# A change to a kernel

A Trainium2 kernel in Tile. Each change is traced through the code before it is run; then its result is given, and at the end why.

## The inputs

From the reference program:

~~~python
kernel_name = 'mk_seq_postln_d1_jaxref_r4_a786d5'
_drawn_inputs = setup_inputs
def setup_inputs(seed: int=0):
    np.random.seed(seed)
    _w = jnp.asarray
    def _L0_attn_setup():
        import jax, jax.numpy as jnp
        import numpy as np
        B, N, E, H = (2, 512, 256, 16)
        D = E // H
        LN_EPS = 1e-05
        key = jax.random.key(seed)
        k1, k2 = jax.random.split(key)
        x = jax.random.normal(k1, (B, N, E), dtype=jnp.float32)
        gamma = jnp.ones((E,), dtype=jnp.float32)
        beta = jnp.zeros((E,), dtype=jnp.float32)
        w_qkv = jax.random.normal(k2, (3 * E, E), dtype=jnp.float32) * E ** (-0.5)
        return {'x': x, 'gamma': gamma, 'beta': beta, 'w_qkv': w_qkv}
    _L0_attn_in = _L0_attn_setup()
    def _L0_ffn_setup():
        import jax, jax.numpy as jnp
        import numpy as np
        D_IN, D_HID = (256, 1024)
        def _ternary(key, shape):
            return jax.random.randint(key, shape, -1, 2).astype(jnp.float32)
        def _tlin(x, w, s):
            return jnp.einsum('bsi,oi->bso', x, w) * s
        key = jax.random.key(seed)
        ks = jax.random.split(key, 12)
        inv = lambda fan: 1.0 / np.sqrt(fan).astype(np.float32)
        return {'x': jax.random.normal(ks[0], (4, 512, D_IN), dtype=jnp.float32), 'w1_w': _ternary(ks[1], (D_HID, D_IN)), 'w1_s': jax.random.uniform(ks[2], (D_HID,), dtype=jnp.float32) * inv(D_IN), 'w2_w': _ternary(ks[3], (D_HID, D_IN)), 'w2_s': jax.random.uniform(ks[4], (D_HID,), dtype=jnp.float32) * inv(D_IN), 'h1_w': _ternary(ks[5], (D_HID, D_HID)), 'h1_s': jax.random.uniform(ks[6], (D_HID,), dtype=jnp.float32) * inv(D_HID), 'h2_w': _ternary(ks[7], (D_HID, D_HID)), 'h2_s': jax.random.uniform(ks[8], (D_HID,), dtype=jnp.float32) * inv(D_HID), 'w3_w': _ternary(ks[9], (D_IN, D_HID)), 'w3_s': jax.random.uniform(ks[10], (D_IN,), dtype=jnp.float32) * inv(D_HID)}
    _L0_ffn_in = _L0_ffn_setup()
    _d = {'L0_attn_x': _L0_attn_in['x'], 'L0_attn_gamma': _L0_attn_in['gamma'], 'L0_attn_beta': _L0_attn_in['beta'], 'L0_attn_w_qkv': _L0_attn_in['w_qkv'], 'L0_ffn_w1_w': _L0_ffn_in['w1_w'], 'L0_ffn_w1_s': _L0_ffn_in['w1_s'], 'L0_ffn_w2_w': _L0_ffn_in['w2_w'], 'L0_ffn_w2_s': _L0_ffn_in['w2_s'], 'L0_ffn_h1_w': _L0_ffn_in['h1_w'], 'L0_ffn_h1_s': _L0_ffn_in['h1_s'], 'L0_ffn_h2_w': _L0_ffn_in['h2_w'], 'L0_ffn_h2_s': _L0_ffn_in['h2_s'], 'L0_ffn_w3_w': _L0_ffn_in['w3_w'], 'L0_ffn_w3_s': _L0_ffn_in['w3_s']}
    _x0 = _d['L0_attn_x']
    _d['L0_attn_x'] = jax.random.normal(jax.random.fold_in(jax.random.key(seed), 1), (1, 4096, 256), dtype=_x0.dtype)
    del _x0
    return _d
def setup_inputs(seed=0):
    import zlib
    import numpy as np
    out = dict(_drawn_inputs(seed))
    spreads = {'L0_attn_gamma': (1.0, 0.2), 'L0_attn_beta': (0.0, 0.1)}
    factors = {'L0_ffn_w1_w': 8.0,
     'L0_ffn_w1_s': 8.0,
     'L0_ffn_w2_w': 8.0,
     'L0_ffn_w2_s': 8.0,
     'L0_ffn_h1_w': 8.0,
     'L0_ffn_h1_s': 8.0,
     'L0_ffn_h2_w': 8.0,
     'L0_ffn_h2_s': 8.0,
     'L0_ffn_w3_w': 8.0,
     'L0_ffn_w3_s': 8.0}
    for name, (base, spread) in spreads.items():
        noise = np.random.default_rng([zlib.crc32(name.encode()), seed]).standard_normal(out[name].shape)
        drawn = base * np.exp(spread * noise) if base else spread * noise
        out[name] = jnp.asarray(drawn.astype(out[name].dtype))
    for name, factor in factors.items():
        out[name] = (out[name] * factor).astype(out[name].dtype)
    return out
~~~

## The kernel

This version passes the check below. Parts that the changes do not touch are left out, as marked.

~~~python
from contextlib import ExitStack, contextmanager
import concourse.bass as bass
import concourse.tile as tile
from concourse import mybir
from concourse.masks import make_identity
F32 = mybir.dt.float32
FR = mybir.dt.float32r
AF = mybir.ActivationFunctionType
ALU = mybir.AluOpType
AX = mybir.AxisListType
PSUM = bass.MemoryType.PSUM
DRAM = bass.MemoryType.DRAM
N, E, H, D = 4096, 256, 16, 16
HID = 1024
HALF = 512
# ... lines 16 to 21 stand in the diff
QB = 4
EXTRA = 5.0
HOLD = 5
# ... lines 25 to 32 stand in the diff
TRANSPOSE = 0.14
BLOCK = 84.0
NEG = -3e38
WEIGHTS = (("w1T", 2, HID), ("w2T", 2, HID), ("h1T", 8, HID), ("h2T", 8, HID), ("w3T", 8, E))
def tokens(ap):
    return ap.rearrange("(t p) e -> p t e", p=P)
class Layer:
    def __init__(self, tc, a):
        self.tc, self.nc, self.a = tc, tc.nc, a
# ... lines 42 to 51 stand in the diff
        block = self.nc.cur_bb.bb
        start = len(block.instructions)
        yield
        last = {}
        for i in block.instructions[start:]:
            if i.engine in engines:
                if i.engine in last:
                    self.after(i, last[i.engine])
                last[i.engine] = i.name
    def chain(self, key):
        inst = self.nc.cur_bb.bb.instructions[-1]
# ... lines 63 to 68 stand in the diff
            dram = self.pool(ctx, "dram", space=DRAM)
            cst = self.pool(ctx, "cst")
            self.small = self.pool(ctx, "small", 4)
            self.qaug = [dram.tile([H, 48, B], F32, name=f"qaug{b}") for b in range(NB)]
            self.kaug = [dram.tile([H, KR, B], F32, name=f"kaug{b}") for b in range(NB)]
            self.vaug = [dram.tile([NQ, P, 4, 4, D + 1], F32, name=f"vaug{b}") for b in range(NB)]
            self.attn = [dram.tile([B, E], F32, name=f"attn{b}") for b in range(NB)]
            self.ident = cst.tile([P, P], F32, name="ident")
            make_identity(nc, self.ident)
            self.mhalf = cst.tile([P, 4], F32, name="mhalf")
            nc.gpsimd.memset(self.mhalf, -0.5)
            self.wbad = cst.tile([P, 22], F32, name="wbad")
            self.wseq = (
                [("glu", g, 0) for g in range(4)]
                + [(n, g, k) for n in ("h1T", "h2T") for g in range(4) for k in range(2)]
                + [("w3T", 0, k) for k in range(2)]
            )
            self.sc = {}
            for n in ("w1_s", "w2_s", "h1_s", "h2_s"):
                self.sc[n] = cst.tile([P, 8], F32, name=n)
            self.w1_half = cst.tile([P, 8], F32, name="w1_half")
            self.s3 = cst.tile([P, E], F32, name="s3")
            with ExitStack() as fctx, self.in_order(mybir.EngineType.PE):
                self.layer(fctx)
            bad = self.verdict(cst)
            with tc.If(bad > 0), ExitStack() as gctx:
                self.general(gctx)
    def scales(self):
        for n, t in self.sc.items():
            self.nc.sync.dma_start(t, self.a[n].rearrange("(c p) -> p c", p=P))
        self.nc.gpsimd.tensor_scalar(self.w1_half, self.sc["w1_s"], 0.5, None, ALU.mult)
        s3 = self.a["w3_s"].rearrange("(o f) -> o f", o=1)
        self.nc.sync.dma_start(self.s3, s3.broadcast_to([P, E]))
    def layernorm(self, dst, src):
        nc, small = self.nc, self.small
        mv = small.tile([P, 4, 2], F32, name="mv")
        for t in range(4):
            st = small.tile([P, 6], F32, name="st")
            nc.vector.bn_stats(st, src[:, t])
            nc.vector.bn_aggr(mv[:, t], st)
        ve = small.tile([P, 4], F32, name="ve")
        nc.gpsimd.tensor_scalar(ve, mv[:, :, 1], EPS, None, ALU.add)
        rs = small.tile([P, 4], F32, name="rs")
        nc.gpsimd.tensor_tensor(rs, ve, self.mhalf, ALU.pow)
        mr = small.tile([P, 4], F32, name="mr")
        nc.vector.scalar_tensor_tensor(mr, mv[:, :, 0], -1.0, rs, ALU.mult, ALU.mult)
# ... lines 115 to 121 stand in the diff
            xb = wk.tile([P, 4, E], F32, name="xb")
            nc.sync.dma_start(xb, tokens(a["x"][b * B : (b + 1) * B]))
            self.layernorm(xb, xb)
            return xb
# ... lines 126 to 132 stand in the diff
                    xn[:, c], tp, AF.Identity, bias=bet[:, c : c + 1], scale=gam[:, c : c + 1]
                )
                yield 4 * TRANSPOSE, True
            xh = wk.tile([P, 2, B], FR, name="xh")
            nc.vector.tensor_copy(xh, xn)
            xl = wk.tile([P, 2, B], FR, name="xl")
            nc.vector.tensor_tensor(xl, xn, xh.bitcast(F32), ALU.subtract)
            parts[b] = xh, xl
        w = one.tile([P, 2, 3 * E], F32, name="wqkv")
# ... lines 142 to 146 left out
        parts = {}
        with self.tc.high_priority():
            xb = norm(0)
            yield from front(0, xb)
        xb = norm(1)
        wh = one.tile([P, 2, 3 * E], FR, name="wh")
        nc.vector.tensor_copy(wh, w)
        wl = one.tile([P, 2, 3 * E], FR, name="wl")
# ... lines 155 to 157 left out
        vst = [one.tile([P, NQ, 4, 4, D + 1], F32, name=f"vst{i}") for i in range(2)]
        for v in vst:
            nc.gpsimd.memset(v, 1.0)
        for b in range(NB):
# ... lines 162 to 173 stand in the diff
                nc.vector.tensor_tensor(kl, kp, kh.bitcast(F32), ALU.subtract)
                for g, i in enumerate(order):
                    for T in range(2):
# ... lines 177 to 183 stand in the diff
                        yield from front(b + 1, xb)
# ... lines 185 to 203 stand in the diff
        ctx = actx
        one = self.pool(ctx, "a1")
        small = self.pool(ctx, "as", 3)
        mk = self.pool(ctx, "mk", 2)
        sk = self.pool(ctx, "sk", 2)
# ... lines 209 to 215 stand in the diff
        self.tail = False
        self.ahead = 0.0
        finished = set()
        queue = list(ORDER[:-1])
        slots = [None] * SLOTS
        turn = 0
        project = self.projections(pctx)
        def piece():
            nonlocal project, turn
            if project:
                for x in project:
                    return x
                project = None
                pctx.close()
                self.feed_pools(fctx)
            for _ in range(SLOTS):
                if not slots[turn] and queue and queue[0] in finished:
                    slots[turn] = self.feed(queue.pop(0), turn)
                if slots[turn]:
# ... lines 235 to 261 stand in the diff
        tri = one.tile([P, P], FR, name="tri")
        nc.vector.tensor_copy(tri, tri_f)
        opsum = ps.tile([P, B], F32, name="opsum")
        nc.vector.memset(opsum, 0.0)
        self.scales()
        steps = [(qb, qd) for qb in ORDER for qd in range(NQ)]
        order = {
            "m": [(qb, qd, kb) for qb, qd in steps for kb in range(qb + 1)],
            "s": [(qb, qd, kb) for qb, qd in steps for kb in [qb] + list(range(qb))],
        }
        loaded, tiles = {"m": 0, "s": 0}, {}
        def fetch(kind, key):
            seq = order[kind]
            j = seq.index(key)
            while loaded[kind] < min(j + 2, len(seq)) and seq[loaded[kind]][2] <= self.projected:
                qb, qd, kb = nxt = seq[loaded[kind]]
                kt = (mk if kind == "m" else sk).tile([P, 2, B], FR, name=kind + "k")
# ... lines 279 to 285 stand in the diff
                    vt = sk.tile([P, 4, 4, D + 1], F32, name="vk")
                    nc.sync.dma_start(
                        vt.rearrange("p t h d -> p (t h d)"), self.vaug[kb][qd].rearrange("p t h d -> p (t h d)")
                    )
                tiles[kind, nxt] = kt, vt
                loaded[kind] += 1
# ... lines 292 to 302 stand in the diff
            for kb in range(qb + 1):
                kt, _ = fetch("m", (qb, qd, kb))
# ... lines 305 to 366 stand in the diff
            for j in range(4):
                nc.tensor.matmul(
                    opsum[32 * j : 32 * j + D + 1, lo:], vt[:, t, j], pt[j // 2][:, j % 2, lo:],
                    start=first, stop=last,
                )
            if not last:
                return
# ... lines 374 to 380 stand in the diff
                rl = small.tile([P, 4, 4], F32, name="rl")
                nc.vector.reciprocal(rl, trv[:, :, :, D])
                ao = wk.tile([P, 4, 4, D], F32, name="ao")
                nc.vector.tensor_tensor(ao, trv[:, :, :, 0:D], rl.unsqueeze(3).to_broadcast([P, 4, 4, D]), ALU.mult)
                nc.sync.dma_start(
                    tokens(self.attn[qb][:, qd * 64 : (qd + 1) * 64]), ao.rearrange("p t j d -> p t (j d)")
# ... lines 387 to 412 stand in the diff
                extra = min(EXTRA, 0.8 * size[i])
                lead = size[i] + extra
                yield False
# ... lines 416 to 483 stand in the diff
        for _ in self.feed(ORDER[-1], 0):
            pass
    def feed_pools(self, ctx):
        self.fw = [self.pool(ctx, f"fw{i}", 3, side="right") for i in range(SLOTS)]
        self.fa = self.pool(ctx, "fa", 4, side="right")
        self.fk = self.pool(ctx, "fk", side="right")
        self.ft = self.pool(ctx, "ft", 2, side="right")
        self.wtiles = [[], []]
    def weights(self, slot, n):
        while len(self.wtiles[slot]) < min(n, len(self.wseq)):
            wt = self.fw[slot].tile([P, 4, 256], FR, name="wt")
            for dst, src in self.sources(len(self.wtiles[slot]), wt):
                self.nc.gpsimd.dma_start(dst, src)
            self.wtiles[slot].append(wt)
        return self.wtiles[slot]
    def start(self, b, slot):
        nc, fk = self.nc, self.fk
        x1 = fk.tile([P, 4, E], F32, name=f"x1{slot}")
        nc.sync.dma_start(x1, tokens(self.a["x"][b * B : (b + 1) * B]))
        at = fk.tile([P, 4, E], F32, name="at")
        nc.sync.dma_start(at, tokens(self.attn[b]))
        nc.gpsimd.tensor_tensor(at, x1, at, ALU.add)
        self.layernorm(x1, at)
        return x1
    def sources(self, j, wt):
        n, g, k = self.wseq[j]
        cols = slice(256 * g, 256 * (g + 1))
        view = lambda name: self.a[name].rearrange("(k p) c -> p k c", p=P)
        if n == "glu":
            return [(wt[:, 2 * i : 2 * i + 2], view(("w1T", "w2T")[i])[:, :, cols]) for i in range(2)]
        return [(wt, view(n)[:, 4 * k : 4 * k + 4, cols])]
    def inspect(self, j, wt):
        nc = self.nc
        raw = self.traw.tile([P, 4, 256], F32, name="raw")
        for dst, src in self.sources(j, raw):
            nc.sync.dma_start(dst, src)
        nc.vector.scalar_tensor_tensor(
            raw, raw, 1.0, wt.bitcast(F32), ALU.mult, ALU.not_equal, accum_out=self.wbad[:, j : j + 1]
        )
# ... lines 523 to 532 stand in the diff
        def pause(n):
            until = self.clock + n
            while self.clock < until and not self.tail:
                yield None, True
        def split(src, hi, lo):
            eng = nc.vector if self.tail else nc.gpsimd
            eng.tensor_copy(hi, src)
            eng.tensor_tensor(lo, src, hi.bitcast(F32), ALU.subtract)
        def pair(pool=None):
# ... lines 542 to 611 stand in the diff
                    self.chain("table")
                self.hold = HOLD
                self.ahead += HOLD / 2
                h = [pair(), pair()]
# ... lines 616 to 639 stand in the diff
        nc.gpsimd.tensor_tensor(ys, ys, x1, ALU.add)
        self.layernorm(ys, ys)
        nc.sync.dma_start(tokens(a["out"][b * B : (b + 1) * B]), ys)
    def general(self, ctx):
        nc, a, sc = self.nc, self.a, self.sc
        fk = self.fk = self.pool(ctx, "fkg")
        fw = self.pool(ctx, "fwg")
        hp = self.pool(ctx, "hpg", 16)
        tmp = self.pool(ctx, "tmpg", 3)
        ps = self.pool(ctx, "fpsg", 8, space=PSUM)
        w = []
        for name, kc, cols in WEIGHTS:
            w.append(fw.tile([P, kc, cols], F32, name=name))
            nc.sync.dma_start(w[-1], a[name].rearrange("(k p) c -> p k c", p=P))
        w1, w2, h1, h2, w3 = w
        bank = lambda: ps.tile([P, B], F32, name="bank")
        def product(wt, c, parts):
            out = bank()
            for k, v in enumerate(parts):
                nc.tensor.matmul(out, wt[:, k, c * P : (c + 1) * P], v, start=k == 0, stop=k == len(parts) - 1)
            return out
        for b in range(NB):
            x1 = self.start(b, 0)
            xt = fk.tile([P, 2, B], F32, name="xt")
            for c in range(2):
                tp = bank()
                for t in range(4):
                    nc.tensor.transpose(tp[:, t * P : (t + 1) * P], x1[:, t, c * P : (c + 1) * P], self.ident)
# ... lines 668 to 670 left out
            for c in range(8):
# ... lines 672 to 674 left out
                h.append(hp.tile([P, B], F32, name="h"))
                nc.vector.scalar_tensor_tensor(h[-1], s2, sc["w2_s"][:, c : c + 1], g, ALU.mult, ALU.mult)
            for wt, sn in ((h1, "h1_s"), (h2, "h2_s")):
                parts, h = h, []
                for c in range(8):
                    s = product(wt, c, parts)
                    h.append(hp.tile([P, B], F32, name="h"))
                    nc.scalar.activation(h[-1], s, AF.Gelu, scale=sc[sn][:, c : c + 1])
            ys = fk.tile([P, 4, E], F32, name="ys")
            for u in range(2):
                yp = bank().rearrange("p (t e) -> p t e", e=E)
# ... lines 686 to 695 left out
    def verdict(self, cst):
        nc = self.nc
        with ExitStack() as ctx:
            ps = self.pool(ctx, "vps", space=PSUM)
            bad = cst.tile([P, 1], F32, name="bad")
            nc.vector.tensor_reduce(bad, self.wbad, AX.X, ALU.add)
            one = cst.tile([P, 1], F32, name="one")
# ... lines 703 to 710 left out
def kernel(**inputs):
# ... lines 712 to 727 left out
    aps = {
        k[:-3]: nc.dram_tensor(k, v.shape, mybir.dt.from_np(v.dtype), kind="ExternalInput").ap()
        for k, v in arrays.items()
    }
    aps["out"] = nc.dram_tensor("out", (N, E), F32, kind="ExternalOutput").ap()
# ... lines 733 to 736 left out
~~~

## The check

Each version is built for the chip and then run in the instruction-level simulator with its race detector on. The run must end, and the outputs must be finite and agree with the reference within bounds. A version can fail by a data race, a semaphore race, a deadlock, NaN or inf, wrong values, a read of memory that it has not written, or a refusal by the build. The simulator fills memory that was never written with NaN and refuses most reads of bytes that still belong to an earlier tile. Tile gives a tile its slot at its first write; tiles of one tag take their slots in the order in which the code first writes them, while other ready work may be reordered; a deadlock over slots is found when the kernel is built. The race detector takes semaphore waits and drains, with what follows from them, as order. Queue order serves between TensorE's matmuls and transposes, except in the row-tile case below; on another engine it does not order a compute instruction's write after an earlier compute instruction's read, whatever the distance. It also counts as data races, when nothing orders them, two engines on one PSUM bank and 32-partition quadrant, reads included; two matmuls from different row tiles of one tiling mode into one bank and quadrant; and two Pool instructions in which different Q7 cores both read or both write the same 16 partitions, the cores being counted from each operand's start partition. A wait on an engine's compute instruction covers its earlier compute instructions. Most reads of SBUF or PSUM bytes last written under another tensor's name are refused, padding included.

## Change 1, to the kernel above

~~~diff
--- before.py
+++ after.py
@@ -16,6 +16,7 @@
 EPS = 1e-5
 P = 128
 B = 512
+KH = P // 2
 NB = N // B
 NQ = H // 4
 KR = 50
@@ -25,8 +26,9 @@
 BACK = 0.06
 PB = 7
 SLOTS = 2
-ROW = 3
-EARLY = 2.0
+LAG = 3
+MOST = 3
+SLACK = 2.0
 ORDER = (0, 1, 3, 4, 5, 6, 7, 2)
 FIRST = 2
 MM = 0.233
@@ -42,10 +44,9 @@
         self.last = {}
     def pool(self, ctx, name, bufs=1, **kw):
         return ctx.enter_context(self.tc.tile_pool(name=name, bufs=bufs, reuse_waits="tile", **kw))
-    def after(self, inst, name):
+    def after(self, inst, name, kind=mybir.DependencyClass.NoSync):
         self.tc.add_manual_dep(
-            inst, name, mybir.DependencyInfo(mybir.DependencyClass.NoSync, mybir.DependencyReason.DATA),
-            reason="in order",
+            inst, name, mybir.DependencyInfo(kind, mybir.DependencyReason.DATA), reason="in order"
         )
     @contextmanager
     def in_order(self, *engines):
@@ -63,6 +64,42 @@
         if key in self.last:
             self.after(inst, self.last[key])
         self.last[key] = inst.name
+    def duo(self):
+        return self.ps.tile([P, 2, B], F32, name="f", tag="f", bufs=4 if self.plain else 1)
+    def single(self):
+        if self.plain:
+            return self.duo()[:, 0]
+        return self.ps.tile([P, B], F32, name="s", tag="s", bufs=5)
+    def free(self):
+        while self.clock < self.taken and not self.plain:
+            yield None, True
+    def products2(self, outs, ops, cost, whole=False, again=False):
+        n = len(ops[0])
+        if self.plain or whole:
+            i = 0
+            for out, op in zip(outs, ops):
+                for j, (w, x) in enumerate(op):
+                    self.nc.tensor.matmul(out, w, x, start=j == 0, stop=j == n - 1)
+                    i += 1
+                    if i % 8 == 0 or i == 2 * n:
+                        yield cost * ((i - 1) % 8 + 1), True
+            return
+        for turn in range(2):
+            self.midway = turn == 1 or again
+            while (turn or again) and (self.guard is None or self.apart < 3):
+                yield None, True
+            for j in range(n):
+                for e in range(2):
+                    rows = slice(P // 2 * e, P // 2 * (e + 1))
+                    w, x = ops[e ^ turn][j]
+                    self.nc.tensor.matmul(
+                        outs[e ^ turn], w[rows], x[rows], start=turn == j == 0, stop=turn == 1 and j == n - 1
+                    )
+                    if (turn or again) and not j and not e:
+                        self.after(self.nc.cur_bb.bb.instructions[-1], self.guard, mybir.DependencyClass.Sync)
+                self.guard = None
+                self.midway = turn == 0 or j < n - 1
+                yield cost, j == n - 1
     def run(self):
         tc, nc, a = self.tc, self.nc, self.a
         with ExitStack() as ctx:
@@ -115,7 +152,7 @@
         for t in range(4):
             nc.scalar.activation(dst[:, t], src[:, t], AF.Identity, bias=mr[:, t : t + 1], scale=rs[:, t : t + 1])
     def projections(self, ctx):
-        nc, a, ps = self.nc, self.a, self.ps
+        nc, a = self.nc, self.a
         one = self.pool(ctx, "p1", side="right")
         wk = self.pool(ctx, "pw", 2, side="right")
         def norm(b):
@@ -126,7 +163,7 @@
         def front(b, xb):
             xn = wk.tile([P, 2, B], F32, name="xn", bufs=1)
             for c in range(2):
-                tp = ps.tile([P, B], F32, name="m", tag="m")
+                tp = self.single()
                 for t in range(4):
                     nc.tensor.transpose(tp[:, t * P : (t + 1) * P], xb[:, t, c * P : (c + 1) * P], self.ident)
                 nc.scalar.activation(
@@ -162,12 +199,14 @@
             xh, xl = parts.pop(b)
             prods = [(wh, xh, c) for c in range(2)] + [(wl, xh, c) for c in range(2)] + [(wh, xl, c) for c in range(2)]
             for off, dst, order in ((E, self.kaug, (0, 0, 1)), (0, self.qaug, (0, 1, 0))):
-                kp = ps.tile([P, 2, B], F32, name="s", tag="s", bufs=3)
-                for T in range(2):
-                    for n, (wp, xp, c) in enumerate(prods):
-                        nc.tensor.matmul(
-                            kp[:, T], wp[:, c, off + T * P : off + (T + 1) * P], xp[:, c], start=n == 0, stop=n == 5
-                        )
+                yield from self.free()
+                kp = self.duo()
+                yield from self.products2(
+                    [kp[:, T] for T in range(2)],
+                    [[(wp[:, c, off + T * P : off + (T + 1) * P], xp[:, c]) for wp, xp, c in prods] for T in range(2)],
+                    MM,
+                )
+                self.taken = self.clock + 4
                 kh = wk.tile([P, 2, B], FR, name="kh")
                 nc.scalar.copy(kh, kp)
                 kl = wk.tile([P, 2, B], FR, name="kl")
@@ -177,7 +216,6 @@
                         (nc.scalar if b == 0 and i == 0 else nc.sync).dma_start(
                             dst[b][8 * T : 8 * T + 8, 16 * g : 16 * g + 16, :], (kh, kl)[i][:, T].bitcast(F32)
                         )
-                yield 12 * MM, True
                 if dst is self.kaug:
                     nc.sync.dma_start(self.kaug[b][:, 48:KR, :], ones)
                     if b + 1 < NB:
@@ -185,19 +223,23 @@
                         if b + 2 < NB:
                             xb = norm(b + 2)
             v = vst[b % 2]
-            vps = ps.tile([P, 4, E], F32, name="s", tag="s", bufs=3)
-            for t in range(4):
-                for n, (wp, xp, c) in enumerate(prods):
-                    nc.tensor.matmul(
-                        vps[:, t], xp[:, c, t * P : (t + 1) * P], wp[:, c, 2 * E :], start=n == 0, stop=n == 5
-                    )
+            yield from self.free()
+            vps = self.duo().rearrange("p u (t e) -> p (u t) e", e=E)
+            for t in range(2):
+                yield from self.products2(
+                    [vps[:, u] for u in (t, t + 2)],
+                    [[(xp[:, c, u * P : (u + 1) * P], wp[:, c, 2 * E :]) for wp, xp, c in prods] for u in (t, t + 2)],
+                    MM / 2, again=t == 1,
+                )
+            self.taken = self.clock + 3
             for t in range(4):
                 nc.scalar.copy(v[:, :, t, :, 0:D], vps[:, t].rearrange("p (q h d) -> p q h d", q=NQ, d=D))
             nc.sync.dma_start(
                 self.vaug[b].rearrange("q p t h d -> p q (t h d)"), v.rearrange("p q t h d -> p q (t h d)")
             )
             self.projected = b
-            yield 12 * MM, True
+            if self.plain:
+                yield 0.0, True
     def layer(self, ctx):
         nc = self.nc
         actx, pctx, fctx = ExitStack(), ExitStack(), ctx
@@ -209,7 +251,13 @@
         qp = self.pool(ctx, "qp", QB)
         pp = self.pool(ctx, "pp", PB)
         wk = self.pool(ctx, "aw", 2)
-        ps = self.ps = self.pool(ctx, "aps", space=PSUM)
+        sctx = ExitStack()
+        self.ps = self.pool(sctx, "sps", space=PSUM)
+        self.plain = True
+        self.guard = None
+        self.apart = 0
+        self.midway = False
+        self.taken = 0
         self.projected = -1
         self.clock = 0
         self.hold = 0
@@ -235,27 +283,29 @@
                     x = next(slots[turn], None)
                     if x is None:
                         slots[turn] = None
-                    elif x[0] is not None:
+                    elif x[0] is not None or self.midway:
                         return x
                 turn = (turn + 1) % SLOTS
             return None, True
         while self.projected < FIRST - 1:
             piece()
-        half = P // 2
+        sctx.close()
+        ps = self.ps = self.pool(ctx, "aps", space=PSUM)
+        self.plain = False
         pick_f = wk.tile([P, 2, P], F32, name="ao")
         nc.gpsimd.memset(pick_f, 0.0)
         tri_f = wk.tile([P, P], F32, name="ao")
         nc.gpsimd.memset(tri_f, NEG)
         for e in range(2):
-            rows = slice(half * e, half * (e + 1))
+            rows = slice(KH * e, KH * (e + 1))
             for i in range(2):
                 nc.vector.tensor_copy(
-                    pick_f[rows, i, half * i : half * (i + 1)], self.ident[rows, half * e : half * (e + 1)]
+                    pick_f[rows, i, KH * i : KH * (i + 1)], self.ident[rows, KH * e : KH * (e + 1)]
                 )
-            nc.gpsimd.memset(tri_f[rows, 0:half], 0.0)
+            nc.gpsimd.memset(tri_f[rows, 0:KH], 0.0)
             nc.gpsimd.affine_select(
-                out=tri_f[rows, 0:half], in_=tri_f[rows, 0:half], compare_op=ALU.is_ge, fill=NEG, base=0,
-                pattern=[[-1, half]], channel_multiplier=1,
+                out=tri_f[rows, 0:KH], in_=tri_f[rows, 0:KH], compare_op=ALU.is_ge, fill=NEG, base=0,
+                pattern=[[-1, KH]], channel_multiplier=1,
             )
         pick = one.tile([P, 2, P], FR, name="pick")
         nc.vector.tensor_copy(pick, pick_f)
@@ -279,7 +329,7 @@
                 for e in range(2):
                     hs = slice(4 * qd + e, 4 * qd + 4, 2)
                     nc.sync.dma_start(
-                        kt[half * e : half * e + KR].bitcast(F32), self.kaug[kb][hs].rearrange("r p t -> p r t")
+                        kt[KH * e : KH * e + KR].bitcast(F32), self.kaug[kb][hs].rearrange("r p t -> p r t")
                     )
                 vt = None
                 if kind == "s":
@@ -292,11 +342,12 @@
             return tiles[kind, key]
         qtile = {}
         def row_max(qb, qd):
+            nonlocal wa
             qt = qtile[qb, qd] = qp.tile([P, 2, B], FR, name="qt")
             for e in range(2):
                 hs = slice(4 * qd + e, 4 * qd + 4, 2)
                 nc.sync.dma_start(
-                    qt[half * e : half * e + 48].bitcast(F32), self.qaug[qb][hs].rearrange("r p t -> p r t")
+                    qt[KH * e : KH * e + 48].bitcast(F32), self.qaug[qb][hs].rearrange("r p t -> p r t")
                 )
             mp = small.tile([P, 2, 2, 4, NB], F32, name="mp")
             nc.gpsimd.memset(mp, NEG)
@@ -305,62 +356,66 @@
                 for t in range(4):
                     k1 = (t + 1) * P if kb == qb else B
                     for r in range(2):
-                        m = ps.tile([P, 2, B], F32, name="s", tag="s", bufs=3)
-                        for e in range(2):
-                            rows = slice(half * e, half * e + 48)
-                            nc.tensor.matmul(
-                                m[:, e, :k1], qt[rows, r, t * P : (t + 1) * P], kt[rows, r, :k1],
-                                start=True, stop=kb != qb,
-                            )
-                        for i in range(2 if kb == qb else 0):
-                            for e in range(2):
-                                rows = slice(half * e, half * (e + 1))
-                                nc.tensor.matmul(
-                                    m[:, e, k1 - P + half * i : k1], pick[rows, i], tri[rows, : P - half * i],
-                                    start=False, stop=i == 1,
-                                )
-                        nc.vector.tensor_reduce(mp[:, r, :, t, kb], m[:, :, :k1], AX.X, ALU.max)
-                        yield k1 / (2 * B)
+                        def half(e, kb=kb, kt=kt, t=t, k1=k1, r=r):
+                            m = self.single()
+                            rows = slice(KH * e, KH * e + 48)
+                            whole = slice(KH * e, KH * (e + 1))
+                            todo = [(m[:, :k1], qt[rows, r, t * P : (t + 1) * P], kt[rows, r, :k1])]
+                            if kb == qb:
+                                todo += [(m[:, k1 - P + KH * i : k1], pick[whole, i], tri[whole, : P - KH * i]) for i in range(2)]
+                            def finish():
+                                x = nc.vector.tensor_reduce(mp[:, r, e, t, kb : kb + 1], m[:, :k1], AX.X, ALU.max)
+                                return x.ins.name
+                            return todo, finish
+                        yield half
+                        wa += k1 / (2 * B)
             mx = small.tile([P, 2, 2, 4], F32, name="mx")
             nc.vector.tensor_reduce(mx.rearrange("p e r t -> p r e t"), mp, AX.X, ALU.max)
             def rows():
-                tr = ps.tile([P, 2, B], F32, name="s", tag="s", bufs=3)[:, 0]
+                tr = self.single()
                 nc.tensor.transpose(tr[:16, :P], mx.rearrange("p e r t -> p (e r t)"), self.ident)
-                nm = small.tile([16, P], F32, name="nm")
+                nm = small.tile([16, P], F32, name="nm", bufs=2)
                 nc.scalar.mul(nm, tr[:16, :P], -1.0)
-                hl = small.tile([16, 2, P], FR, name="hl")
+                hl = small.tile([16, 2, P], FR, name="hl", bufs=2)
                 nc.scalar.mul(hl[:, 0], tr[:16, :P], -1.0)
                 nc.vector.tensor_tensor(hl[:, 1], nm, hl[:, 0].bitcast(F32), ALU.subtract)
                 for e in range(2):
                     for g in range(2):
-                        r0 = half * e + 48 + g
+                        r0 = KH * e + 48 + g
                         nc.sync.dma_start(
                             qt[r0 : r0 + 1].bitcast(F32).rearrange("o r (t q) -> o (r t) q", q=P),
                             hl[8 * e : 8 * e + 8, g].bitcast(F32),
                         )
-            late.append([2, rows])
-        def scores(qb, qd, kb, t):
+            late.append([self.clock + 5, rows])
+        def scores(qb, qd, kb, t, *ends_of):
             qt = qtile[qb, qd]
             kt, _ = fetch("s", (qb, qd, kb))
             lo = t * P if kb == qb else 0
-            pt = []
+            pt, done = [], []
             for r in range(2):
-                s = ps.tile([P, 2, B], F32, name="s", tag="s", bufs=3)
-                for e in range(2):
-                    rows = slice(half * e, half * e + KR)
-                    nc.tensor.matmul(
-                        s[:, e, lo:], kt[rows, r, t * P : (t + 1) * P], qt[rows, r, lo:], start=True, stop=True
-                    )
                 p = pp.tile([P, 2, B], F32, name="p")
-                nc.scalar.activation(p[:, :, lo:], s[:, :, lo:], AF.Exp, scale=0.25)
-                self.chain("table")
-                if kb == qb:
-                    nc.gpsimd.affine_select(
-                        out=p[:, :, lo : lo + P], in_=p[:, :, lo : lo + P], compare_op=ALU.is_ge,
-                        fill=0.0, base=0, pattern=[[0, 2], [1, P]], channel_multiplier=-1,
-                    )
                 pt.append(p)
-                yield pt
+                def half(e, r=r, p=p):
+                    s = self.single()
+                    rows = slice(KH * e, KH * e + KR)
+                    def finish():
+                        nonlocal left
+                        x = nc.scalar.activation(p[:, e, lo:], s[:, lo:], AF.Exp, scale=0.25).ins.name
+                        self.chain("table")
+                        done.append(e)
+                        if len(done) % 2:
+                            return x
+                        if kb == qb:
+                            nc.gpsimd.affine_select(
+                                out=p[:, :, lo : lo + P], in_=p[:, :, lo : lo + P], compare_op=ALU.is_ge,
+                                fill=0.0, base=0, pattern=[[0, 2], [1, P]], channel_multiplier=-1,
+                            )
+                        if len(done) == 4:
+                            left -= 1
+                            pending.append((self.clock, qb, qd, kb, t, *ends_of, pt))
+                        return x
+                    return [(s[:, lo:], kt[rows, r, t * P : (t + 1) * P], qt[rows, r, lo:])], finish
+                yield half
         def product(qb, qd, kb, t, first, last, pt):
             lo = t * P if kb == qb else 0
             _, vt = tiles["s", (qb, qd, kb)]
@@ -374,7 +429,7 @@
             osb = wk.tile([P, B], F32, name="osb", bufs=1)
             nc.scalar.copy(osb, opsum)
             def divide():
-                tr = ps.tile([P, 2, B], F32, name="s", tag="s", bufs=3)[:, 0]
+                tr = self.single()
                 for t in range(4):
                     nc.tensor.transpose(tr[:, t * P : (t + 1) * P], osb[:, t * P : (t + 1) * P], self.ident)
                 trv = tr.rearrange("p (t j c) -> p t j c", j=4, c=32)
@@ -387,26 +442,27 @@
                 )
                 if qd == NQ - 1:
                     finished.add(qb)
-            late.append([2, divide])
+            late.append([self.clock + 6, divide])
         late = []
         begun, now, wa, wb = 0, 0, 0.0, 0.0
         size = [4 * qb + 2.5 for qb, _ in steps]
         left = sum(4 * (qb + 1) for qb, _ in steps)
+        ends = 4 * (steps[-1][0] + 1) * NQ
         whole = left - sum(4 * (qb + 1) for qb, _ in steps[: NQ * FIRST])
         self.done = 0.0
         lead = 0.0
         pending = []
         def ahead():
-            nonlocal begun, wa
+            nonlocal begun
             for s in steps:
                 while self.projected < s[0]:
-                    piece()
-                for w in row_max(*s):
-                    wa += w
-                    yield
+                    if piece()[0] is None:
+                        self.clock += 1
+                        apart()
+                yield from row_max(*s)
                 begun += 1
         def behind():
-            nonlocal now, wb, lead, left
+            nonlocal now, wb, lead
             for i, (qb, qd) in enumerate(steps):
                 now = i
                 grow = size[i + 1] - size[i] if i + 1 < len(steps) else 0
@@ -416,68 +472,107 @@
                 units = [(kb, t) for kb in [qb] + list(range(qb)) for t in range(4)]
                 for n, u in enumerate(units):
                     lead = size[i] + grow * n / len(units) + extra
-                    for pt in scores(qb, qd, *u):
+                    for half in scores(qb, qd, *u, n == 0, n + 1 == len(units)):
+                        yield half
                         wb += (4 - u[1]) / 8 if u[0] == qb else 0.5
                         self.ahead = max(0.0, self.ahead - BACK)
-                        if len(pt) == 2:
-                            left -= 1
-                            pending.append((self.clock, qb, qd, *u, n == 0, n + 1 == len(units), pt))
-                        yield True
         def products(n):
             for _ in range(n):
                 _, *x = pending.pop(0)
                 product(*x)
                 if x[5]:
                     break
-        def other():
+        def apart():
+            def half(e):
+                m = self.single()
+                def finish():
+                    x = small.tile([P, 1], F32, name="apart")
+                    return nc.vector.tensor_reduce(x, m[:, :P], AX.X, ALU.max).ins.name
+                return [(m[:, :P], pick[KH * e : KH * e + KH, 0], tri[KH * e : KH * e + KH])], finish
+            slot(half, half)
+        def slot(*halves):
+            x = None
+            jobs = [h(e) for e, h in enumerate(halves)]
+            for n in range(max(len(todo) for todo, _ in jobs)):
+                for todo, _ in jobs:
+                    if n < len(todo):
+                        nc.tensor.matmul(*todo[n], start=n == 0, stop=n == len(todo) - 1)
+            for _, finish in jobs:
+                x = finish() or x
             self.clock += 1
-            ready = sum(x[0] + 1 < self.clock for x in pending)
-            if ready >= 2:
+            if self.guard is None:
+                self.guard = x
+                self.apart = 0
+            else:
+                self.apart += 1
+        def between(n=MOST):
+            if sum(x[0] + LAG <= self.clock for x in pending) >= 2:
                 products(2)
-            else:
-                owed = (NB - 1) * BLOCK * (1 - left / whole) - self.done
-                if (not project and owed < -EARLY or piece()[0] is None) and ready:
-                    products(1)
-            for x in late:
-                x[0] -= 1
+                self.apart += 3
+                return hang(0)
+            if not project:
+                part = 1 - max(0, left - ends) / (whole - ends)
+                owed = max(0.0, part) * (NB - 1 - (left > ends)) * BLOCK + SLACK - self.done
+                n = min(n, int(owed / MM))
+            while n > 0:
+                x, stop = piece()
+                if x is None or stop:
+                    break
+                n -= 1
+            return hang(8)
+        def hang(over):
             n = 0
-            while late and late[0][0] <= 0:
-                late.pop(0)[1]()
-                n += 1
+            for x in list(late):
+                if self.clock >= x[0] + (over if x[1].__name__ == "divide" else 0):
+                    late.remove(x)
+                    x[1]()
+                    n += 1
             return n
         maxima, exps = ahead(), behind()
         next(exps)
-        row, starting, more = 0, True, True
+        starting, more = True, True
         while more:
             can_m = begun < min(now + QB - 1, len(steps))
             can_s = self.hold == 0 or not can_m
             if starting:
                 can_s = can_s and begun > now and not any(f.__name__ == "rows" for _, f in late)
-            if can_m and (wa < wb + lead + self.ahead or not can_s):
-                next(maxima, None)
+            short = wb + lead + self.ahead - wa
+            mj = sj = None
+            if can_m and (short > -2 or not can_s):
+                mj = next(maxima, None)
                 self.hold = max(0, self.hold - 1)
-            elif can_s:
+            if can_s and (short < 2 or mj is None):
                 if 2 * len(pending) + 2 > PB:
                     products(1)
-                got = next(exps, None)
-                more = got is not None
-                starting = got is False
-                if got is not True:
-                    continue
+                    self.apart += 3
+                sj = next(exps, None)
+                more = sj is not None
+                starting = sj is False
+            if mj and sj:
+                slot(mj, sj)
+                between()
+                slot(sj, mj)
+            elif mj or sj:
+                slot(mj or sj, mj or sj)
+            elif starting and more:
+                self.clock += 1
             else:
-                row = ROW
-            row += 1
-            if row >= (ROW if can_m else ROW - 1):
-                row = other()
+                continue
+            between()
         while pending:
             products(1)
+            self.apart += 3
+            while not piece()[1]:
+                pass
+        self.clock += 99
         while late:
             late.pop(0)[1]()
         while queue or any(slots):
             self.clock += 1
-            piece()
+            if piece()[0] is None and self.midway:
+                apart()
         actx.close()
-        self.tail = True
+        self.tail = self.plain = True
         self.tacts = self.pool(fctx, "ta", 4)
         self.traw = self.pool(fctx, "tr", 2)
         self.tps = self.pool(fctx, "tps", 8, space=PSUM)
@@ -523,10 +618,15 @@
     def feed(self, b, slot):
         nc, a, sc, fk, ft = self.nc, self.a, self.sc, self.fk, self.ft
         self.wtiles[slot] = []
-        def bank():
+        def two():
             if self.tail:
-                return self.tps.tile([P, B], F32, name="bank")
-            return self.ps.tile([P, B], F32, name="m", tag="m")
+                return [self.tps.tile([P, B], F32, name="bank") for _ in range(2)]
+            f = self.duo()
+            return [f[:, i] for i in range(2)]
+        def run(*x, **kw):
+            for c, stop in self.products2(*x, **kw):
+                self.done += c or 0.0
+                yield c, stop
         def spent(c, stop=False):
             self.done += c
             return c, stop
@@ -542,70 +642,76 @@
             return [(pool or self.fa).tile([P, 4, B], FR, name=f"act{slot}") for _ in range(2)]
         x1 = self.start(b, slot)
         self.weights(slot, 2)
-        yield from pause(4)
+        yield from pause(16)
         xh = fk.tile([P, 2, B], FR, name="xh")
         xl = fk.tile([P, 2, B], FR, name="xl")
         for c in range(2):
-            tp = bank()
+            tp = self.tps.tile([P, B], F32, name="bank") if self.tail else self.single()
             for t in range(4):
                 nc.tensor.transpose(tp[:, t * P : (t + 1) * P], x1[:, t, c * P : (c + 1) * P], self.ident)
             nc.scalar.copy(xh[:, c], tp)
             nc.vector.tensor_tensor(xl[:, c], tp, xh[:, c].bitcast(F32), ALU.subtract)
             yield spent(4 * TRANSPOSE, True)
-        yield from pause(1)
+        yield from pause(4)
         h = []
         for c in range(8):
             if c % 4 == 0:
                 h.append(pair())
             wt = self.weights(slot, c // 2 + 2)[c // 2]
             cols = slice(P * (c % 2), P * (c % 2) + P)
-            for i in range(2):
-                s = bank()
-                for k in range(2):
-                    for n, x in enumerate((xh, xl)):
-                        nc.tensor.matmul(s, wt[:, 2 * i + k, cols], x[:, k], start=k == n == 0, stop=k == n == 1)
-                if i == 0:
-                    u = ft.tile([P, B], F32, name="u", bufs=1)
-                    nc.scalar.activation(u, s, AF.Identity, scale=self.w1_half[:, c : c + 1])
-                    th = ft.tile([P, B], F32, name="th")
-                    nc.scalar.activation(th, u, AF.Tanh)
-                    nc.vector.scalar_tensor_tensor(th, th, 1.0, u, ALU.add, ALU.mult)
-                else:
-                    nc.vector.scalar_tensor_tensor(th, s, sc["w2_s"][:, c : c + 1], th, ALU.mult, ALU.mult)
-                    split(th, *(x[:, c % 4] for x in h[-1]))
-                yield spent(4 * MM, True)
+            yield from self.free()
+            s, v = two()
+            yield from run(
+                (s, v), [[(wt[:, 2 * i + k, cols], x[:, k]) for k in range(2) for x in (xh, xl)] for i in range(2)], MM, True
+            )
+            self.taken = self.clock + 3
+            u = ft.tile([P, B], F32, name="u", bufs=1)
+            nc.scalar.activation(u, s, AF.Identity, scale=self.w1_half[:, c : c + 1])
+            w = ft.tile([P, B], F32, name="v", bufs=1)
+            nc.vector.tensor_scalar(w, v, sc["w2_s"][:, c : c + 1], None, ALU.mult)
+            th = ft.tile([P, B], F32, name="th")
+            nc.scalar.activation(th, u, AF.Tanh)
+            nc.vector.scalar_tensor_tensor(th, th, 1.0, u, ALU.add, ALU.mult)
+            (nc.vector if self.tail else nc.gpsimd).tensor_tensor(th, th, w, ALU.mult)
+            split(th, *(x[:, c % 4] for x in h[-1]))
             if self.tail and c % 2:
                 self.inspect(c // 2, wt)
-        yield from pause(2)
+        yield from pause(6)
         for j, sn in ((4, "h1_s"), (12, "h2_s")):
             parts, h = h, []
             if not self.tail:
                 raw = [self.fa.tile([P, 2, B], F32, name=f"raw{i}", bufs=1) for i in range(4)]
-            for c in range(8):
-                g = j + 2 * (c // 2)
+            for d in range(4):
+                g = j + 2 * d
                 wts = self.weights(slot, g + 3)[g : g + 2]
-                cols = slice(P * (c % 2), P * (c % 2) + P)
-                s = bank()
-                for k in range(8):
-                    hi, lo = parts[k // 4]
-                    for n, x in enumerate((hi, lo)):
-                        nc.tensor.matmul(
-                            s, wts[k // 4][:, k % 4, cols], x[:, k % 4], start=k == n == 0, stop=k == 7 and n == 1
-                        )
-                    if k == 3:
-                        yield spent(8 * MM)
+                yield from self.free()
+                outs = two()
+                ops = [
+                    [
+                        (wts[k // 4][:, k % 4, P * i : P * (i + 1)], x[:, k % 4])
+                        for k in range(8)
+                        for x in parts[k // 4]
+                    ]
+                    for i in range(2)
+                ]
+                yield from run(outs, ops, MM)
+                self.taken = self.clock + 3
                 if self.tail:
-                    if c % 2:
-                        for k in range(2):
-                            self.inspect(g + k, wts[k])
-                    if c % 4 == 0:
+                    for k in range(2):
+                        self.inspect(g + k, wts[k])
+                    if d % 2 == 0:
                         h.append(pair(self.tacts if j == 4 else None))
-                    th = ft.tile([P, B], F32, name="th")
-                    nc.scalar.activation(th, s, AF.Gelu, scale=sc[sn][:, c : c + 1])
-                    split(th, *(x[:, c % 4] for x in h[-1]))
-                else:
-                    nc.scalar.activation(raw[c // 2][:, c % 2], s, AF.Identity, scale=sc[sn][:, c : c + 1])
-                yield spent(8 * MM, True)
+                for i, s in enumerate(outs):
+                    c = 2 * d + i
+                    scale = sc[sn][:, c : c + 1]
+                    if self.tail:
+                        th = ft.tile([P, B], F32, name="th")
+                        nc.scalar.activation(th, s, AF.Gelu, scale=scale)
+                        split(th, *(x[:, c % 4] for x in h[-1]))
+                    elif i == 0:
+                        nc.scalar.activation(raw[d][:, i], s, AF.Identity, scale=scale)
+                    else:
+                        nc.vector.tensor_scalar(raw[d][:, i], s, scale, None, ALU.mult)
             if not self.tail:
                 for r in raw:
                     nc.scalar.activation(r, r, AF.Gelu)
@@ -616,24 +722,29 @@
                 for c in range(8):
                     split(raw[c // 2][:, c % 2], *(x[:, c % 4] for x in h[c // 4]))
                 self.weights(slot, g + 5)
-            yield from pause(9)
+            yield from pause(32)
         ys = fk.tile([P, 4, E], F32, name="at")
         wts = self.weights(slot, 22)[20:]
-        for u in range(2):
-            yp = bank().rearrange("p (t e) -> p t e", e=E)
-            for t in range(2):
-                q = (2 * u + t) * P
-                for k in range(8):
-                    hi, lo = h[k // 4]
-                    for n, x in enumerate((hi, lo)):
-                        nc.tensor.matmul(
-                            yp[:, t], x[:, k % 4, q : q + P], wts[k // 4][:, k % 4],
-                            start=k == n == 0, stop=k == 7 and n == 1,
-                        )
+        yield from self.free()
+        yps = [y.rearrange("p (t e) -> p t e", e=E) for y in two()]
+        for t in range(2):
+            yield from run(
+                [yp[:, t] for yp in yps],
+                [
+                    [
+                        (x[:, k % 4, (2 * u + t) * P : (2 * u + t + 1) * P], wts[k // 4][:, k % 4])
+                        for k in range(8)
+                        for x in h[k // 4]
+                    ]
+                    for u in range(2)
+                ],
+                MM / 2, again=t == 1,
+            )
+        self.taken = self.clock + 4
+        for u, yp in enumerate(yps):
             nc.vector.tensor_tensor(
                 ys[:, 2 * u : 2 * u + 2], yp, self.s3.unsqueeze(1).to_broadcast([P, 2, E]), ALU.mult
             )
-            yield spent(4 * MM, True)
         if self.tail:
             for k in range(2):
                 self.inspect(20 + k, wts[k])
~~~

### Trace

1. Hunks, in order.
   - Constants: `KH = 64`, `LAG`, `MOST`, `SLACK`; `ROW` and `EARLY` go.
   - `after` takes a dependency class.
   - New helpers: `duo` (two banks, tag "f"), `single` (one bank, tag "s", 5 bufs), `free`, and `products2`, which splits K=128 into two 64-row turns.
   - Projections: kp, vps and tp move to these helpers.
   - `layer`: a first PSUM pool "sps" while `plain`, then "aps"; new flags.
   - `row_max` and `scores` yield `half(e)` closures; nm and hl go to 2 bufs.
   - `apart`, `slot`, `between` and `hang` replace `other`; the main loop pairs a maximum with an exp.
   - `feed`: `two`, `run`, a new SBUF tile "v", evacuation shared by ACT, DVE and Pool, and w3 through `products2`.

2. PSUM banks. In "sps" every tile is `duo()` with bufs=4: 4×2 = 8 banks. `sctx.close()` comes before "aps", which holds f 1×2, s 5×1 and opsum 1, again 8. Could a projection tile straddle the switch? The loop stops at projected = 1, and with `plain` true the generator parks at `yield 0.0, True`, after the vps copies are emitted. No duo is held there. The tail opens 8 banks after `actx.close()`, and its `feed` takes only `tps` tiles.

3. Row tiles in one bank. For kp, turn 0 has rows 0–63 writing outs[0] and rows 64–127 writing outs[1]; turn 1 swaps them. Outs[0] is thus written by two row tiles, which queue order does not separate. Before turn 1, `while (turn or again) and (self.guard is None or self.apart < 3)` yields, and the first matmul takes a Sync dependency on `self.guard`. Is that guard late enough? `self.guard = None` runs at every j, so also after turn 0's last pair (j=5). The next `slot` stores the name of a reduce or exp whose own matmul is emitted later than that pair. `in_order(PE)` keeps PE in code order. The reduce waits for its matmul, that wait covers earlier PE work, and turn 1's first matmul waits for the reduce. The e=1 matmul follows in the same queue behind that wait. Both banks are ordered.

4. `again`. vps holds u=0,1 in bank 0 and u=2,3 in bank 1. At t=1, turn 0 writes bank 0 from rows 0–63 after t=0's turn 1 wrote it from rows 64–127. With `again=t == 1` the same loop and Sync edge apply. The start on u=1 clears bank 0's bits when u=0 is complete, so no open sum is lost. The Trainium skill's PSUM page says that bits are cleared and data kept. The w3 call follows the same pattern.

5. Next use of "f" (one buffer). Its first matmul waits for the old tile's readers (kh copy and kl subtract, for example), and those waited for turn 1. Could another feed slot take f mid-product? `piece` returns without advancing `turn` when `x[0] is not None or self.midway`. `midway` turns false only at the final pair, whose yield carries a cost, so the same generator resumes and emits the readers. No second user enters.

6. Banks of "s". One `slot` takes two tiles: job 0 in rows 0–63, job 1 in rows 64–127, one bank each. A diagonal half adds two pick/tri matmuls from the same e. A reused bank waits for a reader that waited for its writer. At most two such tiles are open in emission order, under five buffers.

7. Engines on one bank. GLU: ACT reads f[:,0] and DVE f[:,1], different banks. The h layers do the same with i=0 on ACT and i=1 on DVE. kp is read whole by ACT and DVE, but through one tensor, which Tile serialises. Pool's new `tensor_tensor(th, th, w)` touches SBUF only, over all 128 partitions.

8. Halves. `slot(mj, sj)` then `slot(sj, mj)` gives each closure e=0 and e=1 once; `slot(x, x)` does so in one call. `done` holds 1, 2, 3, 4: the mask runs at 2 and 4, when both e of that r are written, and pending is appended at 4. The tuple yields x[5] = last. Reduce output `mp[:, r, e, t, kb : kb + 1]` is [P,1], matching the reduction; the remaining entries keep NEG. The mx reduce is emitted at the next resume, after both halves.

9. p slots: 7. At three pending, 2·3+2 = 8 > 7 forces a product, leaving 4 plus the current 2. qt: with begun at most now+3, rows now to now+3 fit QB = 4. The fetched vk of key j+1 may wait for a product of key j−1 emitted later, but that product does not need j+1, and the pending limit emits it before j+1's products. No cycle.

10. Loop stalls. Starting with late `rows` and no maxima: `self.clock += 1`, then `between` calls `hang(8)`, which fires them at clock+5. In `ahead`, a None from `piece` advances the clock and calls `apart`, which supplies guards. After pending drains, the closing loop calls `apart` when midway; `while not piece()[1]` ends because the None yields carry True. qt rows 48 and 49 are written before scores, since starting requires begun > now and no `rows` in late.

11. `apart` operands: pick and tri are written before any call, each result is one tri value or zeros (0×−3e38 is zero), and its [P,1] output is never read. Finite.

12. SBUF, since "v" adds 2048 bytes. Right side: fw 24576, fa 65536+16384, fk 20480, ft 8192: 135168. Left: cst about 1888, small 640, a1 1536, "as" 1536+192+1024+2048+192+96 = 5088, mk 8192, sk 10368, qp 16384, pp 28672, aw 4096: 76864. Total 212032 against about 212,800, about 800 bytes spare. The cuts to nm and hl return 1536. Some tiles in left-out `verdict` lines could add a little; the skill's SBUF page gives the limit only as approximate.

13. Values: each product keeps all terms (two K halves, start once, stop once). `w = v·w2_s` then `th·w` equals the old factor order up to rounding.

14. Weighing: the riskiest access is turn 1's write into a bank that the other row tile filled; the Sync edge on `self.guard`, reset at each j, closes it. What remains is the narrow SBUF margin and scheduling not visible here. The forecast is a pass.

Verdict before the run: it passes the check (chance of passing: 76 in 100).

### Result

The version passed the check.

## Why change 1 passed

A near version failed with a data race:

~~~text
PsumBankConflict: PSUM bank conflict (core 0): PE WRITE(f_914) and the earlier PE WRITE(f_914) both use PSUM bank 6, partitions 0-31, and nothing orders them: the earlier instruction is PE instruction #374 and engine PE is only synchronized with PE instructions through #354. PSUM collision: two Tensor Engine matmuls from different row tiles (stationary operands at SBUF partitions 64 and 0, tiling mode 64x128) write the same PSUM bank quadrant (partitions 0-127 and 0-127) without ordering. The PE array runs different row tiles of one tiling mode concurrently; on trn2 this is NRT error 1004 (PSUM_COLLISION) at 4 or more fp32 columns per matmul and silently wrong sums at 1-2 columns.
[cut]
~~~

From that version to this one:

~~~diff
--- before.py
+++ after.py
@@ -74,5 +74,5 @@
         while self.clock < self.taken and not self.plain:
             yield None, True
-    def products2(self, outs, ops, cost, whole=False):
+    def products2(self, outs, ops, cost, whole=False, again=False):
         n = len(ops[0])
         if self.plain or whole:
@@ -86,6 +86,6 @@
             return
         for turn in range(2):
-            self.midway = turn == 1
-            while turn and (self.guard is None or self.apart < 3):
+            self.midway = turn == 1 or again
+            while (turn or again) and (self.guard is None or self.apart < 3):
                 yield None, True
             for j in range(n):
@@ -96,5 +96,5 @@
                         outs[e ^ turn], w[rows], x[rows], start=turn == j == 0, stop=turn == 1 and j == n - 1
                     )
-                    if turn and not j and not e:
+                    if (turn or again) and not j and not e:
                         self.after(self.nc.cur_bb.bb.instructions[-1], self.guard, mybir.DependencyClass.Sync)
                 self.guard = None
@@ -230,5 +230,5 @@
                     [vps[:, u] for u in (t, t + 2)],
                     [[(xp[:, c, u * P : (u + 1) * P], wp[:, c, 2 * E :]) for wp, xp, c in prods] for u in (t, t + 2)],
-                    MM / 2,
+                    MM / 2, again=t == 1,
                 )
             self.taken = self.clock + 3
@@ -624,6 +624,6 @@
             f = self.duo()
             return [f[:, i] for i in range(2)]
-        def run(*x):
-            for c, stop in self.products2(*x):
+        def run(*x, **kw):
+            for c, stop in self.products2(*x, **kw):
                 self.done += c or 0.0
                 yield c, stop
@@ -739,5 +739,5 @@
                     for u in range(2)
                 ],
-                MM / 2,
+                MM / 2, again=t == 1,
             )
         self.taken = self.clock + 4
~~~

The riskiest place is a pair of `products2` calls on one two-bank tile: `vps` in the projections, and the w3 products. In `vps`, u=0 and u=1 share one bank and u=2 and u=3 the other; in the w3 products the two t of each `yp` share a bank. The first call ends its turn 1 with rows 64–127 writing outs[0] and rows 0–63 writing outs[1]. The second call's turn 0 swaps these row tiles in the same banks. TensorE queue order does not separate row tiles of one mode; the PSUM page and the message both state this.

`again=t == 1` closes it. The second call waits in `while (turn or again) and (self.guard is None or self.apart < 3)`, then its first matmul takes a Sync edge on `self.guard`. That guard is a reader from a `slot` emitted after the first call's last pair, because `self.guard = None` runs after every pair. The reader waited for a later matmul, so its wait covers the earlier writes.

The near version had this wait and edge only for `turn`, so the second call's turn 0 started unordered. Its message reports exactly that: two writes to `f_914`, stationary operands at partitions 64 and 0, PE synchronized only through #354 while the earlier write is #374. Which of the two call sites it was is not named; `vps` is likely. The simulator pass does not settle behaviour on the chip, which was not run.

The trace in hindsight. The forecast was right. Steps 3 and 4 decided it: the guard is reset at every j, and `again` extends the edge to the second call. Step 5 is false where it says "so the same generator resumes and emits the readers": after the final pair of a t=0 call the generator resumes into the t=1 call, where `self.midway = turn == 1 or again` is set again, and the readers follow that call; still no second user enters. Step 1 is false where it has evacuation shared by "ACT, DVE and Pool": only ACT and DVE read the PSUM tiles, and Pool's multiply works on SBUF tiles, as step 7 says. The sums recount: 8 banks in each PSUM pool of step 2, and 135168 + 76864 = 212032 bytes for the tiles that step 12 counts, about 800 under about 212,800. Step 12's left-out `verdict` tiles stayed a doubt; the build's acceptance settles that they fit. Step 14's scheduling doubt is settled for the simulator only.

To carry over. When a K=128 product is split into two row-tile turns, check every change of row tile on a PSUM bank, including from one call's last turn to the next call's first turn in the same bank, for a wait or an explicit drain rather than queue order.
